# A change to a kernel

A Trainium2 kernel in raw Bass. Each change is traced through the code before it is run; then its result is given, and at the end why.

## The inputs

The reference program's inputs, by name, type and shape:

~~~text
x: float32 [3125, 128]
src: int32 [100000]
dst: int32 [100000]
edge_attr_128: float32 [100000, 128]
edge_type_5: int32 [100000]
edge_weight: float32 [100000]
node_type_3: int32 [3125]
L0_gnn_node_emb: float32 [3, 128]
L0_gnn_W1: float32 [5, 256, 256]
L0_gnn_root1: float32 [256, 256]
L0_gnn_b1: float32 [256]
L0_gnn_W2: float32 [5, 256, 128]
L0_gnn_root2: float32 [256, 128]
L0_gnn_b2: float32 [128]
L0_gnn_W3: float32 [5, 128, 128]
L0_gnn_root3: float32 [128, 128]
L0_gnn_b3: float32 [128]
L1_gnn_W: float32 [128, 128]
L1_gnn_b: float32 [128]
L1_gnn_a: float32 [256]
L1_gnn_ln_w: float32 [128]
L1_gnn_ln_b: float32 [128]
L2_gnn_W: float32 [128, 128]
L2_gnn_b: float32 [128]
L3_gnn_W1: float32 [256, 256]
L3_gnn_b1: float32 [256]
L3_gnn_gamma: float32 [256]
L3_gnn_beta: float32 [256]
L3_gnn_prelu_a: float32 [1]
L3_gnn_W2: float32 [256, 128]
L3_gnn_b2: float32 [128]
~~~

## The kernel

This version passes the check below. Parts that the changes do not touch are left out, as marked.

~~~python
from contextlib import ExitStack
from itertools import count
import numpy as np
import concourse.bass as bass
from concourse import mybir
F32, I32, BF16, F16 = mybir.dt.float32, mybir.dt.int32, mybir.dt.bfloat16, mybir.dt.float16
ALU, ACT, AX = mybir.AluOpType, mybir.ActivationFunctionType, mybir.AxisListType
P = 128
N, E, R = 3125, 100000, 5
TILES = -(-N // P)
NP = TILES * P
CPP = 7
CROWS = -(-E // (P * CPP))
CHUNKS = CROWS * CPP
U = 6
COLS = CHUNKS + U - 1
LEAST, LEAST0 = 3, 25
SPLIT, SPLIT_AT = 3, 32
UH = U // 2
# ... lines 20 to 26 left out
KEYS = D4 * R * TILES
VD = 5
D8 = 8
WPT = P // D8
PAST = 64
AHEAD_OF = 32768
NW = WPT * (TILES - 1)
KW = D8 * TILES
VR = 3
IOTA = 512
TURNED, SPARE = 264, 240
# ... lines 38 to 47 left out
def build(nc, x_nodes, x_t, src_c, dst_c, typ_c, wgt_c, dst_rows, attr, node_type, emb, w1, root1, w2, root2,
          w3, b1r, b2r, emb_parts, gat_w, l2_w, m_w1, m_w2, rows, out):
    ctx = ExitStack()
    with ctx:
# ... lines 52 to 61 left out
        w_tab = dram("w_tab", (NW, P, KW))
# ... lines 63 to 73 left out
        before = sb("before", [P, 32])
# ... lines 75 to 85 left out
        win_tab = sb("win_tab", [1, NW, 4], I32)
        win_base = sb("win_base", [P, NW])
# ... lines 88 to 94 left out
        groups, rest = sb("groups", [1, 32, 4], I32), sb("rest", [1, 32, 4], I32)
# ... lines 96 to 122 left out
        psum = ctx.enter_context(nc.psum_tensor("psum", [P, 8, 512], F32))
# ... lines 124 to 137 left out
        COUNT_SLOTS = 8
# ... lines 139 to 162 left out
        ROWS_AT = NP // 2
        win_first, win_n = side_flat[0:1, ROWS_AT:ROWS_AT + NW], side_flat[0:1, ROWS_AT + NW:ROWS_AT + 2 * NW]
        win_sum = [side_flat[0:1, ROWS_AT + 2 * NW:ROWS_AT + 3 * NW + PADS],
                   hot_r[:, :, :].rearrange("p u n -> p (u n)")[0:1, 0:NW + PADS]]
        WIN_HITS = CPP * NW // 2
        win_hit = xn_flat[0:CROWS, 0:WIN_HITS].bitcast(BF16).rearrange("c (j w) -> c j w", j=CPP)
        win_dn, win_up, win_lo = (xn_flat[:, WIN_HITS + n * NW:WIN_HITS + (n + 1) * NW] for n in range(3))
        WIN_COL = WIN_HITS + 3 * NW
        win_col = xn_flat[:, WIN_COL:WIN_COL + 6 * (NW // P)].rearrange("p (a b) -> p a b", a=6)
        rng_low = xn_flat[0:CROWS, WIN_COL + 6 * (NW // P):WIN_COL + 6 * (NW // P) + CPP]
# ... lines 173 to 204 left out
        s_msg = [[sem(f"s_msg{k}_{q}") for q in range(U)] for k in PASS]
# ... lines 206 to 208 left out
        s_hot = [[sem(f"s_hot{k}_{h}") for h in range(2)] for k in PASS]
        s_one = [sem(f"s_one_{h}") for h in range(2)]
        s_flush = {k: sem(f"s_flush{k}") for k in (2, 3)}
        s_rel_ps, s_rel_t, s_inv_e, s_einv_acc = sem("s_rel_ps"), sem("s_rel_t"), [sem("s_inv_e0"), sem("s_inv_e1")], sem("s_einv_acc")
        s_ht = [sem("s_ht0"), sem("s_ht1")]
        s_y_ps, s_y_ev = [sem("s_y_ps0"), sem("s_y_ps1")], [sem("s_y_ev0"), sem("s_y_ev1")]
        s_y_free, s_y_out = [sem("s_y_free0"), sem("s_y_free1")], [sem("s_y_out0"), sem("s_y_out1")]
        s_key_hot, s_see, s_seen, s_wsum, s_wgone = [
            sem(f"s_{n}") for n in ("key_hot", "see", "seen", "wsum", "wgone")]
        s_w_out, s_ct_out, s_agg_o, s_agg_out = [sem(f"s_{n}") for n in ("w_out", "ct_out", "agg_o", "agg_out")]
        s_win_in, s_dense, s_aggt, s_l2, s_l2_ev = [sem("s_win_in0"), sem("s_win_in1")], sem("s_dense"), sem("s_aggt"), sem("s_l2"), sem("s_l2_ev")
        s_ln_c, s_ln_sq, s_ln_var, s_ln_std = sem("s_ln_c"), sem("s_ln_sq"), sem("s_ln_var"), sem("s_ln_std")
        s_ln = sem("s_ln")
        s_stg, s_tr, s_trev, s_mm, s_mmev = [sem(f"s_{n}") for n in ("stg", "tr", "trev", "mm", "mmev")]
        s_vis, s_vfree, s_win, s_wev, s_heavy_out = [sem(f"s_{n}") for n in ("vis", "vfree", "win", "wev", "heavy_out")]
        s_heavy_in, s_rows_in, s_scaled, s_wide, s_next = [sem(f"s_{n}") for n in ("heavy_in", "rows_in", "scaled", "wide", "next")]
        s_s12, s_diag, s_bc_ps, s_bc = sem("s_s12"), sem("s_diag"), sem("s_bc_ps"), sem("s_bc")
        s_cin, s_cin_done = sem("s_cin"), sem("s_cin_done")
        s_exp, s_max, s_prob, s_prob_free = [sem(f"s_{n}") for n in ("exp", "max", "prob", "prob_free")]
        s_att, s_elu_in, s_elu = sem("s_att"), sem("s_elu_in"), sem("s_elu")
        s_z_out, s_out, s_go = sem("s_z_out"), sem("s_out"), sem("s_go")
        LN_PARTS = (slice(0, TILES // 2), slice(TILES // 2, TILES))
        N_CONST, N_EDGES, N_NODES, N_WEIGHTS = 18, 5, 2, 14
        BLOCKS = TILES // NT5
        def bounded(x, lo, hi, why):
            return nc.s_assert_within(x, lo, hi, skip_runtime_bounds_check_because=why)
        numbers = count(1)
        def loaded(eng, row, signed=(), most=None):
            at = [eng.alloc_register(name=f"row{next(numbers)}") for _ in range(4)]
            eng.load(at, row)
            got = []
            for n, r in enumerate(at):
                if n in signed:
                    got.append(eng.snap(r, min_val=-MOST, max_val=MOST))
                else:
                    kept = eng.alloc_register(name=f"kept{next(numbers)}")
                    eng.reg_alu(kept, r, MASK, op=ALU.bitwise_and)
                    got.append(eng.snap(kept, min_val=0, max_val=MOST if most is None else most[n]))
                    eng.free_register(kept)
            for r in at:
                eng.free_register(r)
            return got
        def tile_ranges(eng, D, of=groups):
            at = slice(D, D + 1) if type(D) is int else bass.ds(D, 1)
            return loaded(eng, of[0:1, at, :].rearrange("a b c -> a (b c)"), signed=(CHUNK,))
        def tile_range(eng, what, D, of=groups):
            return tile_ranges(eng, D, of)[what]
        def window_steps(eng, D):
            if type(D) is int:
                return D * WN // TILES, (D + 1) * WN // TILES
            return eng.snap(D * WN // TILES), eng.snap((D + 1) * WN // TILES)
        def by_relation(t):
            return t.rearrange("p (b e d) -> p b e d", b=WBLOCKS, e=R)
        P0, P1, CHUNK, LAST = range(4)
        MOST, MASK = CHUNKS * NW, 0xFFFFF
        def first_chunk(eng, c):
            return nc.s_assert_within(eng.snap(c), 0, COLS - U, skip_runtime_bounds_check_because="a group's chunks are among those of the edges")
        def alone(eng):
            eng.wait_ge(s_const, N_CONST + 2)
# ... lines 268 to 278 stand in the diff
            return window_of(eng, n + last + D)
# ... lines 280 to 289 stand in the diff
        w_in = [h1_t[:, slot, :].rearrange("p (w n) -> p w n", w=WPT) for slot in range(2)]
        block = ctx.enter_context(nc.Block())
        @block.sync
        def _(sp):
            sp.dma_start(rng_rows[:, :, :], dst_rows).then_inc(s_edges, 16)
            for to, of in ((dst_i, dst_c), (src_i, src_c), (typ_i, typ_c), (edge_f[:, WGT, :], wgt_c)):
                sp.dma_start(to[:, :], of).then_inc(s_edges, 16)
            sp.dma_start(h0_t[:, 0, :], x_t).then_inc(s_nodes, 16)
            sp.dma_start(type_i[:, :], node_type[0:1, :].broadcast_to([SPLIT_ROWS, NP])).then_inc(s_nodes, 16)
            for to, of in ((w1_s, w1), (r1_s, root1), (w2_s, w2), (r2_s, root2), (mw1_s, m_w1), (mw2_s, m_w2)):
                sp.dma_start(to[:, :, :], of).then_inc(s_weights, 16)
            for to, of in ((w3_s, w3), (emb_s, emb), (emb_p, emb_parts), (b1_s, b1r), (b2_s, b2r), (gw_s, gat_w), (l2w_s, l2_w)):
                sp.dma_start(to[:, :], of).then_inc(s_weights, 16)
            sp.dma_start(row_s[:, :], rows[0:1, :].broadcast_to([P, ROW_ALL])).then_inc(s_weights, 16)
            y1_tiles = y1_tab.rearrange("(t n r) f -> t n (r f)", n=P, r=R)
            for D in range(TILES):
                if D % 3 == 0 and D:
                    j = D // 3 - 1
                    sp.wait_ge(s_wev, j * WPB + (2 + WPB))
                    sp.wait_ge(s_heavy_out, 16 * (2 + j))
                    sp.dma_start(heavy_tab[:, :, j, :].rearrange("t p n -> p t n"),
                                 heavy_out[:, (j % 2) * (HW * TILES // WBLOCKS):(j % 2 + 1) * (HW * TILES // WBLOCKS)]
                                 .rearrange("p (t n) -> p t n", t=TILES)).then_inc(s_heavy_out, 16)
                sp.wait_ge(s_y1_ev, D + 1)
                sp.dma_start(y1_tiles[D], y_s[:, :]).then_inc(s_y1_out, 16)
                sp.wait_ge(s_y1_out, D * 16 + 16)
                sp.sem_inc(s_y1_free, 1)
            sp.wait_ge(s_tables, TAB_INVERSE)
            sp.dma_start(inv_rows.rearrange("t r i d -> (t r) i d"), inv_p[:, :, :]).then_inc(s_inv_out, 16)
            sp.wait_ge(s_inv_out, 16)
            def load_inv(D, n):
                for i in range(SPLIT):
                    for q in range(U):
                        at = i * SPLIT_AT + q * R
                        sp.dma_start(inv_b[at:at + R, bass.ds(D % 2, 1), q * P:(q + 1) * P].rearrange("r o d -> r (o d)"),
                                     inv_rows[bass.ds(D, 1), :, i, :].rearrange("o r d -> (o r) d")).then_inc(s_inv_bc, 16)
                sp.wait_ge(s_inv_bc, n * (SPLIT * U * 16) + SPLIT * U * 16)
                sp.sem_inc(s_inv_in, 1)
            def load_heavy(t, slot, n):
                if type(n) is not int or n:
                    sp.sem_inc(s_go, 1)
                    sp.wait_ge(s_heavy_in, n * 16)
                    sp.sem_inc(s_go, 1)
                sp.dma_start(heavy_r[:, bass.ds(slot, 1), :].rearrange("p o n -> p (o n)"),
                             heavy_tab[bass.ds(t, 1), :, :, :].rearrange("o p b n -> (o p) (b n)")).then_inc(s_heavy_in, 16)
            def load_rows(table, t, width, slot, n):
                if type(n) is not int or n:
                    sp.sem_inc(s_go, 1)
                    sp.wait_ge(s_rows_in, n * 16)
                    sp.sem_inc(s_go, 1)
                sp.dma_start(table_r[:, bass.ds(slot, R * width)],
                             table.rearrange("(t n r) f -> t n (r f)", n=P, r=R)[bass.ds(t, 1)].rearrange("o n f -> (o n) f"))\
                    .then_inc(s_rows_in, 16)
            def store_messages(k, table, D, n):
                sp.wait_ge(s_y_ev[k], n + 2)
                sp.dma_start(table.rearrange("(t n r) f -> t n (r f)", n=P, r=R)[bass.ds(D, 1)]
# ... lines 346 to 380 left out
            def store_heavy_counts(t):
                slot = t % 2 if type(t) is int else sp.snap(t % 2)
# ... lines 383 to 399 left out
            def attr_group(k, p, chunk):
                c0 = first_chunk(sp, p * U + chunk)
                for q in range(U):
                    sp.wait_ge(s_free[k], p * U + (q + 1))
                    sp.dma_start(msg_r[:, q, P:2 * P], attr[bass.ds((c0 + q) * P, P), :]).then_inc(s_attr[q], 16)
            def attr_tile(D, other_rows):
# ... lines 406 to 409 left out
                if other_rows is not None:
# ... lines 411 to 419 left out
            def load_counts(D):
                slot = D % 2 if type(D) is int else sp.snap(D % 2)
# ... lines 422 to 433 left out
            _, _, chunk0, n0 = tile_ranges(sp, 0)
# ... lines 435 to 458 left out
        def _(pool):
# ... lines 460 to 479 left out
            iota_to(chunk_dn[:, :], [[-1, CPP]], base=CHUNKS, channel_multiplier=-CPP)
# ... lines 481 to 497 left out
            iota_to(win_lo, [[D8, NW]], base=P)
            iota_to(win_base[:, :], [[KW, NW]], base=P * TILES)
            def gather(k, table, width, of=rest, last=TILES - 1):
                end = tile_range(pool, P1, last, of)
                with pool.Fori(1, end) as p:
                    freed = pool.snap(p * U)
                    for q in range(U):
                        if q % UH == 0:
                            pool.wait_ge(s_free[k], freed + (q + UH))
                            pool.wait_ge(s_idx[k], freed + (q + UH))
# ... lines 508 to 511 left out
                            ).then_inc(s_msg[k][q], 16)
            pool.wait_ge(s_tables, TAB_GROUPS)
            pool.wait_ge(s_win, WN)
            pool.wait_ge(s_y1_out, TILES * 16)
            gather(0, y1_tab, D0)
            pool.wait_ge(s_y_out[0], TILES * 16)
            gather(1, y2_tab, D1)
            pool.wait_ge(s_y_out[1], TILES * 16)
            gather(2, y3_tab, D1)
            pool.wait_ge(s_z_out, 16)
            gather(3, x_tab, P, groups, 0)
        @block.scalar
        def _(act):
            act.wait_ge(s_emb_ps, 1)
            nc.scalar.copy(h0_t[:, 1, :], ps_flat[:, 0:NP]).then_inc(s_h0, 1)
            act.wait_ge(s_h0, 1)
            act.wait_ge(s_nodes, N_NODES * 16)
            def stage_input(D):
                nc.scalar.copy(stage[:, 0, 0, :], h0_t[:, 0, bass.ds(D * P, P)]).then_inc(s_stage1, 1)
            def table_out(D):
                act.wait_ge(s_y1_ps, D + 1)
                act.wait_ge(s_y1_free, D + 1)
                nc.scalar.copy(y_s[:, :], ps_flat[:, 0:R * D0]).then_inc(s_y1_ev, 1)
            def counts_by_place(D):
                act.wait_ge(s_cps, D + 1)
                act.wait_ge(s_csum, D + 1)
                nc.scalar.copy(cnt_g[:, :, :], psum[0:U * R, 4:6, 0:UH * P]).then_inc(s_cev, 1)
            heavy_w = heavy_out.rearrange("p (s t r c d) -> p s c d r t", s=2, t=TILES, r=R, c=WPB)
            def window_out(w):
                act.wait_ge(s_win, w + 1)
                act.wait_ge(s_heavy_out, act.snap(w // WPB) * 16 + 16)
                nc.scalar.copy(heavy_w[:, bass.ds(act.snap(w // WPB % 2), 1), bass.ds(act.snap(w % WPB), 1), :, :, :]
                               .rearrange("p s c d r t -> p (s c d) r t"),
                               psum[:, bass.ds(act.snap(w % 2 * 4 + 3), 1), 0:KEYS].rearrange("p o (d r t) -> p (o d) r t", d=D4, r=R))\
                    .then_inc(s_wev, 1)
            def windows_out(D):
                w0, w1 = window_steps(act, D)
                with act.Fori(w0, w1) as w:
                    window_out(w)
            stage_input(0)
            with act.Fori(0, TILES - 1) as D:
                table_out(D)
                stage_input(D + 1)
                counts_by_place(D)
                windows_out(D)
            table_out(TILES - 1)
            counts_by_place(TILES - 1)
            windows_out(TILES - 1)
            act.wait_ge(s_tables, TAB_GROUPS)
            n_heavy, n_rest = tile_range(act, LAST, 0), groups_of_rest(act)
            def first_rows(k, of, D, tab):
                c0 = first_chunk(act, tile_range(act, CHUNK, D, tab) + U)
                for q in range(U):
                    nc.scalar.copy(idx_r[:, q:q + 1], of[:, q:q + COLS - U + 1][:, bass.ds(c0, 1)]).then_inc(s_idx[k], 1)
            def next_row(k, of, c0, before16, q):
                alone(act)
# ... lines 568 to 574 stand in the diff
                act.wait_ge(s_ct_out, n * 16 + 16)
                nc.scalar.copy(cw_s.rearrange("p (s d) -> p d s", d=D8), win_ps.rearrange("p (d s) -> p d s", d=D8))
                nc.scalar.copy(ct_s, count_ps).then_inc(s_wgone, 1)
                act.wait_ge(s_wgone, n + 2)
                act.sem_inc(s_go, 1)
                act.dma_start(w_tab[bass.ds(w, 1), :, :].rearrange("o p n -> (o p) n"), cw_s).then_inc(s_w_out, 16)
                act.dma_start(count_tab.rearrange("n (s l) -> (n s) l", l=P)[bass.ds(w * KW + P * TILES, KW), :]
                              .rearrange("(b j) l -> j b l", b=2), ct_s).then_inc(s_ct_out, 16)
            def plain_ones(b, h):
                alone(act)
                act.wait_ge(s_hot[2][h], b + 1)
                nc.scalar.activation(one_r[:, h * UH:(h + 1) * UH, :], hot_r[:, h * UH:(h + 1) * UH, :], ACT.Sign).then_inc(s_one[h], 1)
            def one_group(k, of, b, D, chunk):
                before16 = act.snap(b * 16)
                c0 = None if chunk is None else first_chunk(act, (b + 1) * U + chunk)
                x = in_pass(act, k, b, D, n_rest)
                for q in range(U):
                    if k == 2 and q % UH == 0:
# ... lines 593 to 599 stand in the diff
                    with act.Fori(first, last) as b:
                        one_group(k, of, b, D, chunk)
                    one_group(k, of, last, D, tile_range(act, CHUNK, D + 1, rest) if ahead else None)
                    if table is not None:
                        table(D - 1)
                    if extra is not None:
                        extra(D, last)
                    flush(D)
                first_rows(k, of, begin, rest)
                tile(begin)
                with act.Fori(begin + 1, TILES - 1) as D:
                    tile(D)
                tile(TILES - 1, ahead=False)
                if table is not None:
                    table(TILES - 1)
            def all_gathered(k, n):
                for q in range(U):
                    act.wait_ge(s_msg[k][q], n * 16)
                    act.sem_inc(s_go, 1)
            def hidden0(sums):
                nc.scalar.activation(stage[:, 0, :, :], sums, ACT.Relu)
                return sums
            def light0(D):
                alone(act)
                act.wait_ge(s_sums[0], D)
                sums = hidden0(psum[:, bass.ds(D % 2, 1), 0:D0].rearrange("p o (h f) -> p (o h) f", h=2))
                nc.scalar.activation(h1_t[:, :, bass.ds(D * P, P)], sums, ACT.Relu).then_inc(s_ht[0], 1)
            def heavy0():
                act.wait_ge(s_sums[0], TILES)
                nc.scalar.copy(heavy_c[:, 0, :], psum[:, 3, D0:D0 + P])
                sums = hidden0(psum[:, 3, 0:D0].rearrange("p (h f) -> p h f", h=2))
                nc.scalar.activation(h1_t[:, :, 0:P], sums, ACT.Relu).then_inc(s_ht[0], 1)
            def table0(n):
                act.wait_ge(s_y_free[0], n + 1)
                act.wait_ge(s_y_ps[0], n + 1)
                nc.scalar.copy(y_s[:, 0:R * D1], ps_flat[:, 2048:2048 + R * D1]).then_inc(s_y_ev[0], 1)
            def light_table0(D):
                if type(D) is not int or D > 0:
                    table0(D - 1)
            def hidden1(D):
                alone(act)
                act.wait_ge(s_sums[1], D + 1)
                nc.scalar.activation(stage[:, 0, 0, :], psum[:, bass.ds(D % 2, 1), 0:P].rearrange("p o f -> p (o f)"), ACT.Relu)\
                    .then_inc(s_ht[1], 1)
            def heavy1():
                act.wait_ge(s_sums[1], 1)
                nc.scalar.activation(stage[:, 0, 0, :], psum[:, 0, 0:P], ACT.Relu).then_inc(s_ht[1], 1)
            def heavy_counts_out(t):
                slot = t % 2 if type(t) is int else act.snap(t % 2)
                act.wait_ge(s_win, t + (WN + 1))
                act.wait_ge(s_heavy_out, t * 16 + 16 * (1 + WBLOCKS))
                nc.scalar.copy(heavy_c[:, bass.ds(slot, 1), :], psum[:, bass.ds(slot, 1), P:2 * P]).then_inc(s_wev, 1)
            def table1(D):
                act.wait_ge(s_y_free[1], D + 1)
                act.wait_ge(s_y_ps[1], D + 1)
                nc.scalar.copy(y_s[:, 0:R * D1], ps_flat[:, 3072:3072 + R * D1])
# ... lines 656 to 658 left out
            def extra1(D, last):
                window_out_of_psum(extra(act, D, last, n_rest))
            def hidden2(D):
                alone(act)
                act.wait_ge(s_sums[2], D)
                act.wait_ge(s_agg_out, D * 16 - 16) if type(D) is not int or D > 1 else None
# ... lines 665 to 682 left out
            with act.Fori(0, more) as i:
                x = window_of(act, i + done)
                window_out_of_psum(x)
# ... lines 686 to 747 left out
            n_ahead = act.snap((n_heavy + (AHEAD_OF - 1)) % AHEAD_OF)
            first_rows(3, src_i, 0, groups)
            def rows_share(D):
                with act.Fori(share(act, n_ahead, D), share(act, n_ahead, D + 1)) as b:
                    c0, before16 = first_chunk(act, (b + 1) * U + chunk0), act.snap(b * 16)
                    for q in range(U):
                        next_row(3, src_i, c0, before16, q)
# ... lines 755 to 779 left out
        def _(dve):
# ... lines 781 to 790 left out
            for at, n, lo, hi in ((0, TILES, tile_lo, tile_hi), (2, WN, wlo, whi)):
# ... lines 792 to 797 left out
                for m, chunk in enumerate((chunk_dn, chunk_up)):
                    then(V.tensor_tensor(out=rng_b[:, 0:n, :], in0=rng_a[:, 0:n, :],
                                         in1=chunk[:, None, :].broadcast_to(by), op=ALU.mult))
                    then(V.tensor_reduce(out=rng_key[:, at + m, 0:n], in_=rng_b[:, 0:n, :], op=ALU.max, axis=AX.X))
# ... lines 802 to 829 left out
            for j in range(CPP):
                for far, chunk in ((win_dn, chunk_dn), (win_up, chunk_up)):
                    last = V.scalar_tensor_tensor(out=far[0:CROWS, :], in0=win_hit[:, j, :], scalar=chunk[:, j:j + 1], in1=far[0:CROWS, :],
# ... lines 833 to 847 left out
            then(V.tensor_scalar(out=col(4), in0=col(2), scalar1=-1.0, scalar2=float(CHUNKS), op0=ALU.mult, op1=ALU.add))
            then(V.tensor_scalar(out=least_n, in0=pcol[0:TILES, :], scalar1=0.0, scalar2=float(LEAST0 - LEAST), op0=ALU.is_equal, op1=ALU.mult))
            then(V.tensor_scalar(out=least_n, in0=least_n, scalar1=float(LEAST), scalar2=None, op0=ALU.add))
            then(V.tensor_scalar(out=most_first, in0=least_n, scalar1=float(-U), scalar2=float(CHUNKS), op0=ALU.mult, op1=ALU.add))
            then(V.tensor_tensor(out=col(0), in0=col(4), in1=most_first, op=ALU.min))
            then(V.tensor_tensor(out=col(5), in0=col(3), in1=col(0), op=ALU.subtract))
            then(V.tensor_scalar(out=col(6), in0=col(5), scalar1=(U - 1) / 2.0, scalar2=1.0 / U, op0=ALU.add, op1=ALU.mult))
            then(V.tensor_scalar(out=col(7), in0=col(6), scalar1=ROUND, scalar2=None, op0=ALU.add))
            then(V.tensor_scalar(out=col(1), in0=col(7), scalar1=-ROUND, scalar2=least_n, op0=ALU.add, op1=ALU.max))
            wcol = lambda c: rng_wcol[:, c:c + 1]
            V.tensor_reduce(out=wcol(2), in_=psum[0:WN, 7, 2 * P:2 * P + CROWS], op=ALU.max, axis=AX.X)
            then(V.tensor_reduce(out=wcol(3), in_=psum[0:WN, 7, 3 * P:3 * P + CROWS], op=ALU.max, axis=AX.X))
            then(V.tensor_scalar(out=wcol(4), in0=wcol(2), scalar1=-1.0, scalar2=float(CHUNKS), op0=ALU.mult, op1=ALU.add))
            then(V.tensor_scalar(out=wcol(0), in0=wcol(4), scalar1=float(CHUNKS - 1), scalar2=None, op0=ALU.min))
            then(V.tensor_tensor(out=wcol(5), in0=wcol(3), in1=wcol(0), op=ALU.subtract))
            then(V.tensor_scalar(out=wcol(1), in0=wcol(5), scalar1=1.0, scalar2=None, op0=ALU.max))
            dve.sem_inc(s_rng_col, 1)
            dve.wait_ge(s_first_ps, FIRST_ROWS)
            then(V.tensor_copy(rng_row[:, 0:6, 0:32], psum[0:1, 6, 0:192].rearrange("p (a b) -> p a b", a=6)))
            def ranges(to, first, n, before, size, size_of=slice(0, TILES)):
                V.tensor_scalar(out=to[:, size_of, P0], in0=before, scalar1=1.0, scalar2=None, op0=ALU.add)
                then(V.scalar_tensor_tensor(out=to[:, size_of, P1], in0=before, scalar=1.0, in1=n, op0=ALU.add, op1=ALU.add))
                V.tensor_tensor(out=to[:, size_of, LAST], in0=before, in1=n, op=ALU.add)
                then(V.tensor_scalar(out=rng_row[:, 6, size_of], in0=before, scalar1=float(-size), scalar2=float(-size), op0=ALU.mult, op1=ALU.add))
                then(V.tensor_tensor(out=to[:, size_of, CHUNK], in0=rng_row[:, 6, size_of], in1=first, op=ALU.add))
            r_first, r_n, r_before, r_after = (rng_row[:, n, 0:TILES] for n in (0, 1, 2, 7))
            ranges(groups, r_first, r_n, r_before, U)
            then(V.tensor_scalar(out=r_after, in0=r_before, scalar1=rng_row[:, 1, 0:1], scalar2=None, op0=ALU.subtract))
            ranges(rest, r_first, r_n, r_after, U)
            ranges(windows, *(rng_row[:, n, 0:WN] for n in (3, 4, 5)), 1, slice(0, WN))
            dve.sem_inc(s_tables, 1)
            V.memset(win_sum[0], 0.0)
            V.memset(win_sum[1], 0.0)
            wincol = lambda c: win_col[:, c, :]
            blocks = lambda bank: psum[:, bank, 0:NW].rearrange("p (b c) -> p b c", c=P)[:, :, 0:CROWS]
            dve.wait_ge(s_rng_t, 2)
            V.tensor_reduce(out=wincol(2), in_=blocks(4), op=ALU.max, axis=AX.X)
            then(V.tensor_reduce(out=wincol(3), in_=blocks(5), op=ALU.max, axis=AX.X))
            then(V.tensor_scalar(out=wincol(4), in0=wincol(2), scalar1=-1.0, scalar2=float(CHUNKS), op0=ALU.mult, op1=ALU.add))
            then(V.tensor_scalar(out=wincol(0), in0=wincol(4), scalar1=float(CHUNKS - 1), scalar2=None, op0=ALU.min))
            then(V.tensor_tensor(out=wincol(5), in0=wincol(3), in1=wincol(0), op=ALU.subtract))
            then(V.tensor_scalar(out=wincol(4), in0=wincol(5), scalar1=1.0, scalar2=1.0, op0=ALU.max, op1=ALU.add))
            then(V.tensor_scalar(out=wincol(5), in0=wincol(4), scalar1=1.0 / VR, scalar2=ROUND, op0=ALU.mult, op1=ALU.add))
            then(V.tensor_scalar(out=wincol(1), in0=wincol(5), scalar1=-ROUND, scalar2=None, op0=ALU.add))
            dve.sem_inc(s_rng_col, 1)
            dve.wait_ge(s_first_ps, FIRST_WINDOWS)
            for to, bank in ((win_first, 4), (win_n, 5)):
                V.tensor_copy(to[:, 0:NW - TURNED], psum[0:1, bank, TURNED:NW])
                last = V.tensor_copy(to[:, NW - TURNED:NW], psum[0:1, bank, 0:TURNED])
            then(last)
            then(V.tensor_copy(win_sum[0][:, PADS:], win_n))
            upto = 0
            for e in range(9):
                back = PADS - 2 ** e
                then(V.tensor_tensor(out=win_sum[1 - upto][:, PADS:], in0=win_sum[upto][:, PADS:],
                                     in1=win_sum[upto][:, back:back + NW], op=ALU.add))
                upto = 1 - upto
# ... lines 905 to 911 stand in the diff
                c0 = first_chunk(dve, p * U + chunk)
                dve.wait_ge(s_hot[k][1], p)
                last = V.tensor_scalar(out=edge_g[:, DST, :], in0=edge_f[:, DST, bass.ds(c0, U)],
                                       scalar1=tile_lo[:, bass.ds(D, 1)], scalar2=None, op0=ALU.subtract)
                if k == 0:
                    last = V.tensor_copy(rel_g[:, :, 0:U * R], rel_hot[:, bass.ds(c0, U), :].rearrange("p u r -> p (u r)")
                                         [:, None, :].broadcast_to([P, SPLIT, U * R]))
                if plane is not None:
                    last = V.tensor_copy(edge_g[:, plane, :], edge_f[:, plane, bass.ds(c0, U)])
                last.then_inc(s_cols[k], 1)
                dve.wait_ge(s_cols[k], p)
                return c0
            def halves():
                return [(h, slice(h * UH, h * UH + UH)) for h in range(2)]
            def scaled_hots(k, half, plane):
                for q in range(half.start, half.stop):
                    last = V.tensor_scalar(out=hot_r[:, q, :], in0=iota[:, 0:P], scalar1=edge_g[:, DST, q:q + 1],
# ... lines 929 to 935 stand in the diff
                    c = bounded(dve.snap(v * VR + behind), 0, COLS - VR, "a window's chunks are among those of the edges")
                    of = lambda plane, n: edge_f[:, plane, bass.ds(c, VR)][:, :, None].broadcast_to([P, VR, n])
                    to = lambda n: iota[:, None, 0:n].broadcast_to([P, VR, n])
                    alone(dve)
                    dve.wait_ge(s_seen, v)
                    V.scalar_tensor_tensor(out=key_b, in0=of(KEY, KW), scalar=win_base[:, bass.ds(w, 1)], in1=to(KW),
                                           op0=ALU.subtract, op1=ALU.is_equal).then_inc(s_key_hot, 1)
                    V.tensor_tensor(out=low_f, in0=to(P), in1=of(LOW, P), op=ALU.is_equal)
                    V.tensor_tensor(out=low_b, in0=to(P), in1=of(LOW, P), op=ALU.is_equal)
                    alone(dve)
                    dve.wait_ge(s_key_hot, v)
                    V.tensor_tensor(out=weighted_f, in0=key_b, in1=of(WGT, KW), op=ALU.mult).then_inc(s_see, 1)
            dve.wait_ge(s_first_ps, FIRST_EMBW)
            then(V.tensor_copy(w1e_rest[:, :], ps_flat[0:SPLIT_ROWS, 0:R * D0]))
            then(V.tensor_copy(w1e[:, :], w1e_rest[:, :]))
            for i in range(1, SPLIT):
                for j in range(i, SPLIT):
                    part = slice(j * SPLIT_AT, (j + 1) * SPLIT_AT)
                    last = V.tensor_tensor(out=w1e_rest[part, :], in0=w1e_rest[part, :], in1=w1e[part, :], op=ALU.subtract)
                then(last)
                for j in range(i, SPLIT):
                    part = slice(j * SPLIT_AT, (j + 1) * SPLIT_AT)
                    last = V.tensor_copy(w1e[part, :], w1e_rest[part, :])
                then(last)
            dve.sem_inc(s_tables, 1)
            with dve.Fori(0, TILES) as D:
                p0, p1, chunk = tile_ranges(dve, D)[:3]
                with dve.Fori(p0, p1) as p:
                    c0 = first_chunk(dve, p * U + chunk)
                    alone(dve)
                    dve.wait_ge(s_cfree, p)
                    slot = bounded(dve.snap(p % COUNT_SLOTS), 0, COUNT_SLOTS - 1, "it is a remainder")
                    V.scalar_tensor_tensor(out=count_r[:, bass.ds(slot, 1), :].rearrange("p o (u n) -> p (o u) n", u=U),
                                           in0=edge_f[:, DST, bass.ds(c0, U)][:, :, None].broadcast_to([P, U, P]), scalar=tile_lo[:, bass.ds(D, 1)],
                                           in1=iota[:, None, 0:P].broadcast_to([P, U, P]), op0=ALU.subtract, op1=ALU.is_equal)\
                        .then_inc(s_counting, 1)
                w0, w1 = window_steps(dve, D)
                with dve.Fori(w0, w1) as w:
                    v0, v1, off = tile_ranges(dve, w, windows)[:3]
                    with dve.Fori(v0, v1) as v:
                        c = bounded(dve.snap(v + off), 0, COLS - 1, "a block's chunks are among those of the edges")
                        slot = bounded(dve.snap(v % VD), 0, VD - 1, "it is a remainder")
                        alone(dve)
                        dve.wait_ge(s_vfree, v)
                        V.tensor_scalar(out=visit_r[:, bass.ds(slot, 1), 0:P].rearrange("p o n -> p (o n)"), in0=iota_h[:, 0:P],
                                        scalar1=low_src[:, bass.ds(c, 1)], scalar2=None, op0=ALU.is_equal)
                        V.tensor_scalar(out=visit_r[:, bass.ds(slot, 1), P:P + KEYS].rearrange("p o n -> p (o n)"), in0=iota_h[:, 0:KEYS],
                                        scalar1=wbase[:, bass.ds(w, 1)], scalar2=key_f[:, bass.ds(c, 1)], op0=ALU.add, op1=ALU.is_equal)\
                            .then_inc(s_vis, 1)
            dve.wait_ge(s_win, WN)
            V.memset(edge_f[:, INV, :], 0.0)
            dve.wait_ge(s_csum, TILES + 1)
            then(V.tensor_copy(cnt[:, :, :], psum[:, 6, 0:TILES * R].rearrange("p (t r) -> p t r", r=R)))
            then(V.tensor_reduce(out=inv_tot[:, :], in_=cnt[:, :, :], op=ALU.add, axis=AX.X))
            then(V.tensor_scalar(out=inv_tot[:, :], in0=inv_tot[:, :], scalar1=1.0, scalar2=None, op0=ALU.max))
            then(V.tensor_scalar(out=cnt[:, :, :], in0=cnt[:, :, :], scalar1=1.0, scalar2=None, op0=ALU.max))
# ... lines 992 to 1016 left out
            with dve.Fori(1, TILES) as D:
                p0, p1, chunk = tile_ranges(dve, D, rest)[:3]
                with dve.Fori(p0, p1) as p:
                    c0 = group_columns(0, D, p, chunk)
# ... lines 1021 to 1035 left out
                    V.tensor_tensor(out=edge_f[:, INV, bass.ds(c0, U)], in0=edge_f[:, INV, bass.ds(c0, U)],
# ... lines 1037 to 1086 left out
            def layer_norm(n, x, to, sq, width, meanwhile=None):
# ... lines 1088 to 1093 left out
                if meanwhile is not None:
# ... lines 1095 to 1129 left out
            def larger(D, slot, h):
                dve.wait_ge(s_prob_free, D * PARTS + (h + 1))
                if type(D) is not int:
# ... lines 1133 to 1135 left out
            def times_counts(D, slot, h):
                if h == 0:
                    dve.wait_ge(s_cin_done, D + 1)
                    if type(D) is not int:
                        dve.sem_inc(s_go, 1)
                dve.wait_ge(s_exp, D * PARTS + (h + 1))
                if type(D) is not int:
# ... lines 1143 to 1201 left out
        def _(pe):
# ... lines 1203 to 1205 left out
            def close(to, done=None):
                last = T.matmul(to, zeros_b[:, 0:P], zeros_b[:, 0:to.shape[-1]], start=False, stop=True)
                if done is not None:
# ... lines 1209 to 1223 left out
            for n, (of, by) in enumerate(((0, ident), (1, ident), (1, before))):
                T.matmul(psum[0:1, 6, 32 * n:32 * n + 32], rng_col[:, of:of + 1], by[0:TILES, 0:32], start=True, stop=True)
                last = T.matmul(psum[0:1, 6, 32 * n + 96:32 * n + 128], rng_wcol[:, of:of + 1], by[0:WN, 0:WN],
# ... lines 1227 to 1229 left out
            for i, far in enumerate((win_dn, win_up)):
                for b in range(NW // P):
                    last = T.transpose(psum[:, 4 + i, b * P:b * P + CROWS], far[0:CROWS, b * P:(b + 1) * P], ident[0:CROWS, 0:CROWS])
# ... lines 1233 to 1238 left out
            for i in range(2):
                for b in range(NW // P):
# ... lines 1241 to 1245 left out
            def sum_counts(D):
                pe.wait_ge(s_cev, D + 1)
                for q in range(U):
                    last = T.matmul(psum[:, 6, bass.ds(D * R, R)], cnt_g[:, q // UH, q % UH * P:q % UH * P + P],
                                    ident[0:U * R, q * R:(q + 1) * R], start=q == 0, stop=q == U - 1)
                last.then_inc(s_csum, 1)
            def first_table(D):
# ... lines 1253 to 1259 left out
                if type(D) is not int:
                    sum_counts(D - 1)
                for h in range(2):
                    T.matmul(psum[0:U * R, 4 + h, 0:UH * P], zeros_b[:, 0:U * R], zeros_b[:, 0:UH * P], start=True, stop=False)
                with pe.Fori(p0, p1) as p:
                    c0, slot = first_chunk(pe, p * U + chunk), pe.snap(p % COUNT_SLOTS)
                    alone(pe)
                    pe.wait_ge(s_counting, p)
                    for h in range(2):
                        last = T.matmul(psum[0:U * R, 4 + h, 0:UH * P],
                                        rel_hot[:, bass.ds(c0, U), :].rearrange("p u r -> p (u r)"),
                                        count_r[:, bass.ds(slot, 1), h * UH * P:(h + 1) * UH * P].rearrange("p o n -> p (o n)"),
                                        start=False, stop=False)
                    last.then_inc(s_cfree, 1)
                for h in range(2):
                    last = T.matmul(psum[0:U * R, 4 + h, 0:UH * P], zeros_b[:, 0:U * R], zeros_b[:, 0:UH * P],
# ... lines 1276 to 1278 left out
                with pe.Fori(w0, w1) as w:
                    v0, v1 = tile_ranges(pe, w, windows)[:2]
                    window = psum[:, bass.ds(pe.snap(w % 2 * 4 + 3), 1), 0:KEYS].rearrange("p o n -> p (o n)")
                    alone(pe)
                    pe.wait_ge(s_wev, w + 1)
                    clear(window)
                    with pe.Fori(v0, v1) as v:
                        slot = bounded(pe.snap(v % VD), 0, VD - 1, "it is a remainder")
                        T.matmul(window, zeros_b[:, 0:P], zeros_b[:, 0:KEYS], start=False, stop=False)
                        pe.wait_ge(s_vis, v)
                        T.matmul(window, visit_r[:, bass.ds(slot, 1), 0:P].rearrange("p o n -> p (o n)"),
                                 visit_r[:, bass.ds(slot, 1), P:P + KEYS].rearrange("p o n -> p (o n)"),
                                 start=False, stop=False).then_inc(s_vfree, 1)
                    close(window, s_win)
# ... lines 1293 to 1306 left out
            def inverse_counts(p, slot):
                alone(pe)
                pe.wait_ge(s_rel_t, p)
                for h in range(2):
                    T.matmul(psum[:, 6 + h, 0:UH * P], rel_t[:, :],
                             inv_b[:, bass.ds(slot, 1), h * UH * P:(h + 1) * UH * P].rearrange("p o n -> p (o n)"),
                             start=True, stop=True).then_inc(s_inv_e[h], 1)
            def window_sums(x):
                v0, v1, _ = window_visits(pe, x)
# ... lines 1316 to 1318 left out
                with pe.Fori(v0, v1) as v:
# ... lines 1320 to 1327 left out
            def group_sums(k, p, D, slot, chunk_sums, first=False, last=False):
# ... lines 1329 to 1335 left out
                for q in range(U):
                    if q % UH == 0:
                        pe.wait_ge((s_one if k == 2 else s_hot[k])[q // UH], p if k == 2 else after)
# ... lines 1339 to 1342 left out
                    if k == 0 and q == UH:
# ... lines 1344 to 1347 left out
            def gathering(k, start, chunk_sums, stop, between=None, after=None):
                def tile(D, slot):
                    first, _, _, last = tile_ranges(pe, D, rest)
                    start(D, slot)
                    group_sums(k, first, D, slot, chunk_sums, first=True)
                    if between is not None:
# ... lines 1354 to 1357 left out
                    if after is not None:
# ... lines 1359 to 1383 left out
            def table_rows(k, D, at, n_src, weights, width):
                pe.wait_ge(s_ht[k], D + 1)
                pe.wait_ge(s_y_ev[k], D + 1)
                for lo in range(0, width, 512):
                    cols = slice(lo, min(width, lo + 512))
                    for h in range(n_src):
                        last = T.matmul(ps_flat[:, at + lo:at + cols.stop], stage[:, 0, h, :], weights(h, cols),
# ... lines 1391 to 1405 left out
            def heavy_sums1(evicted, slot, to=None):
                pe.wait_ge(s_y_ev[0], evicted)
                for r in range(R):
                    last = T.matmul(heavy_acc(2) if to is None else to, y_s[:, r * P:(r + 1) * P], heavy(slot, r), start=False, stop=False)
# ... lines 1410 to 1412 left out
            def between0(D):
                if type(D) is not int:
                    table2(D - 2)
                heavy_sums0(D - 1, pe.snap((D - 1) % 2) if type(D) is not int else 0)
            def after0(D, last):
                if type(D) is not int:
# ... lines 1419 to 1452 left out
            def table3(D):
                table_rows(1, D, 3072, 1, lambda h, cols: w3_s[:, cols], 6 * D1)
                heavy_counts(D, D % 2 if type(D) is int else pe.snap(D % 2))
# ... lines 1456 to 1461 left out
            def start2(D, slot):
                pe.wait_ge(s_flush[2], D - 1 if type(D) is not int else 1)
# ... lines 1464 to 1482 left out
            gathering(2, start2, chunk2, stop2,
                      lambda D: heavy_sums2(D - 1, pe.snap((D - 1) % 2) if type(D) is not int else 0))
# ... lines 1485 to 1491 left out
            def dense(k, n_src, weights, at, width):
# ... lines 1493 to 1499 left out
                def multiply(b):
                    pe.wait_ge(s_trev, k * BLOCKS + b + 1)
                    pe.wait_ge(s_mmev, k * BLOCKS + b + 1)
                    for j in range(NT5):
                        for h in range(n_src):
                            lo = (j * n_src + h) * P
                            last = T.matmul(ps_flat[:, at + j * width:at + (j + 1) * width], y_s[:, lo:lo + P], weights(h),
# ... lines 1507 to 1545 left out
            def new_x(n, D, slot):
                to = psum[:, 4 + slot, 0:P]
                pe.wait_ge(s_aggt, n)
                if type(n) is not int or n > 2:
# ... lines 1550 to 1566 left out
            with pe.Fori(1, WIDE // 2) as t:
                for slot in range(2):
                    D = pe.snap(t * 2 + (slot + 1))
                    prior = bounded(pe.snap(D - 1), 1, WIDE, "D is at least 3 here")
# ... lines 1571 to 1581 left out
def kernel(x, src, dst, edge_attr_128, edge_type_5, edge_weight, node_type_3, L0_gnn_node_emb, L0_gnn_W1, L0_gnn_root1,
# ... lines 1583 to 1601 left out
    dst_all = np.concatenate([A(dst), np.full(CHUNKS * P - E, PAD_NODE, A(dst).dtype)])
# ... lines 1603 to 1624 left out
~~~

## The check

Each version is built for the chip and then run in the instruction-level simulator with its race detector on. The run must end, and the outputs must be finite and agree with the reference within bounds. A version can fail by a data race, a semaphore race, a deadlock, NaN or inf, wrong values, a read of memory that it has not written, or a refusal by the build. The simulator fills memory that was never written with NaN and refuses most reads of bytes that still belong to an earlier tile.

## Change 1, to the kernel above

~~~diff
--- before.py
+++ after.py
@@ -268,11 +268,11 @@
         def groups_of_rest(eng):
             return tile_range(eng, LAST, TILES - 1, rest)
         def window_of(eng, x):
-            x = bounded(eng.snap((x + (AHEAD_OF - 1)) % AHEAD_OF), 0, PAST * NW, "it counts groups of the passes")
-            past = eng.snap((x // NW + (PAST - 1)) // PAST)
-            over = bounded(eng.snap((x + (AHEAD_OF - (NW - 1))) % AHEAD_OF * past), 0, PAST * NW, "it is how far x lies past the last window")
-            slot = bounded(eng.snap(x - over), 0, NW - 1, "the last window comes again where x is past it")
-            return x, over, slot, bounded(eng.snap((slot + TURNED) % NW), 0, NW - 1, "it is a remainder")
+            x = bounded(eng.snap(x - 1), 0, PAST * NW, "it counts groups of the passes")
+            slot = eng.alloc_register(name=f"slot{next(numbers)}")
+            eng.reg_alu(slot, x, NW - 1, op=ALU.min)
+            slot = eng.snap(slot, min_val=0, max_val=NW - 1)
+            return x, bounded(eng.snap(x - slot), 0, PAST * NW, "it is how far x lies past the last window"), slot
         def in_pass(eng, k, p, D, n):
             return window_of(eng, p if k == 0 else n + p + (D - 1) if k == 1 else n * 2 + p + WIDE)
         def extra(eng, D, last, n):
@@ -280,10 +280,13 @@
         def left_over(eng, n):
             return eng.snap(n * 3 + (WIDE + 1)), eng.snap(n * -3 + (NW - WIDE))
         def window_visits(eng, x):
-            at, over, slot, _ = x
-            v0, v1, c0, n_last = loaded(eng, win_tab[0:1, bass.ds(slot, 1), :].rearrange("a b c -> a (b c)"),
-                                        most=(MOST, MOST, CHUNKS, CHUNKS))
-            return eng.snap(v0 + over * n_last), eng.snap(v1 + over * n_last), c0
+            at, over, slot = x
+            v0, n, c0, last = loaded(eng, win_tab[0:1, bass.ds(slot, 1), :].rearrange("a b c -> a (b c)"),
+                                     most=(MOST, CHUNKS, CHUNKS, CHUNKS))
+            v0 = eng.snap(v0 + over * last)
+            return v0, eng.snap(v0 + n), c0
+        def window_at(eng, slot):
+            return bounded(eng.snap((slot + TURNED) % NW), 0, NW - 1, "it is a remainder")
         def share(eng, n, D):
             return eng.snap(n * (D - 1) // WIDE + 1, min_val=1, max_val=MOST)
         win_ps, count_ps = psum[:, 2, 0:KW], psum[0:TURN, 2, 2 * P:4 * P].rearrange("p (b n) -> p b n", b=2)
@@ -568,7 +571,7 @@
                 act.wait_ge(s_msg[k][q], before16)
                 nc.scalar.copy(idx_r[:, q:q + 1], of[:, q:q + COLS - U + 1][:, bass.ds(c0, 1)]).then_inc(s_idx[k], 1)
             def window_out_of_psum(x):
-                n, _, _, w = x
+                n, w = x[0], window_at(act, x[2])
                 alone(act)
                 act.wait_ge(s_wsum, n + 1)
                 act.wait_ge(s_w_out, n * 16 + 16)
@@ -593,7 +596,8 @@
                         plain_ones(b, q // UH)
                     if chunk is not None:
                         next_row(k, of, c0, before16, q)
-                window_out_of_psum(x)
+                    if q == UH - 1:
+                        window_out_of_psum(x)
             def gathering(k, of, flush, table=None, extra=None, begin=1):
                 def tile(D, ahead=True):
                     first, _, chunk, last = tile_ranges(act, D, rest)
@@ -905,7 +909,7 @@
             visited = win_sum[upto][:, PADS:]
             V.scalar_tensor_tensor(out=win_tab[:, :, 0], in0=visited, scalar=1.0, in1=win_n, op0=ALU.add, op1=ALU.subtract)
             V.tensor_copy(win_tab[:, :, 3], win_n[:, NW - 1:NW].broadcast_to([1, NW]))
-            V.tensor_scalar(out=win_tab[:, :, 1], in0=visited, scalar1=1.0, scalar2=None, op0=ALU.add)
+            V.tensor_copy(win_tab[:, :, 1], win_n)
             then(V.tensor_copy(win_tab[:, :, 2], win_first))
             dve.sem_inc(s_tables, 1)
             def group_columns(k, D, p, chunk, plane=None):
@@ -929,7 +933,7 @@
                                            scalar2=edge_g[:, plane, q:q + 1], op0=ALU.is_equal, op1=ALU.mult)
                 return last
             def window_hots(x):
-                w = x[3]
+                w = window_at(dve, x[2])
                 v0, v1, c0 = window_visits(dve, x)
                 behind = dve.snap(c0 - v0 * VR)
                 with dve.Fori(v0, v1) as v:
~~~

### Trace

1. Hunks in order.
 - `window_of`: x, over and slot are now formed with `reg_alu(..., op=ALU.min)` and a subtraction, in one new register. The tuple shrinks from four entries to three.
 - `window_visits`: column 1 of `win_tab` is read as a count n, and v1 becomes v0 + n. `window_at` is new and turns the slot by TURNED.
 - `window_out_of_psum`: w comes from `window_at(act, x[2])`.
 - `one_group` on ScalarE: `window_out_of_psum(x)` moves from after the q loop to q == 2. It touches bank 2, s_wsum, s_wgone, s_w_out, s_ct_out, cw_s and ct_s.
 - VectorE: `win_tab[:, :, 1]` becomes a copy of `win_n`.
 - `window_hots`: w comes from `window_at(dve, x[2])`.

2. Constants. TILES = 25, WPT = 16, NW = 384, KW = 200, CHUNKS = 784, U = 6, UH = 3, PAST*NW = 24576.

3. Does the new slot equal the old one? Argument 1: old x = (1 + 32767) % 32768 = 0, past = (0 + 63)//64 = 0, over 0, slot 0. New: x = 0, min(0, 383) = 0, over 0. Argument 200: both give x = 199, over 0, slot 199. Argument 384: x = 383, old past 0, slot 383; new min is 383, over 0. Argument 385: old x = 384, past = (1 + 63)//64 = 1, over = (384 + 32385) % 32768 = 1, slot 383. New: slot 383, over 1. At x = 24576, old past is 127//64 = 1 and over 24193, and the new form agrees. The index arithmetic is unchanged over the whole bounded range.

4. Can x - 1 go negative? In pass 0, p begins at P0 = before + 1, which is 1 for the first group. In pass 1, n + p + (D-1) with p ≥ 1 and D ≥ 1 is at least 1. `left_over` starts at n*3 + WIDE + 1. So x ≥ 0 at run time. A static lower bound below zero is narrowed by `bounded(..., 0, PAST * NW, ...)`, and signed snapped values already occur in `behind = dve.snap(c0 - v0 * VR)`.

5. Is the register use sound? `slot` is written by `reg_alu`, then becomes a value only through `eng.snap(slot, min_val=0, max_val=NW - 1)`, and the register is not rewritten afterwards. The name is unique through `next(numbers)`. Unlike `loaded`, there is no `free_register`. ScalarE's `gathering` traces `one_group` six times a pass over three passes, plus the extras. Whether that meets a limit cannot be read from the printed lines; the Trainium skill does not say how many registers a sequencer has. The source operand `x` is a snapped value where `loaded` passed a raw register; nothing printed refuses that. Both remain build risks, not findings.

6. Do the visit ranges agree? `win_tab[:, :, 0]` = visited + 1 - win_n. The old column 1 was visited + 1, and the new v1 = v0 + n = visited + 1 - win_n + win_n, the same number. With visited = 5 and n = 2: v0 = 4, v1 = 6 both ways. Past the last window, old v1 + over*n_last equals the new (v0 + over*last) + n. With over = 3 and last = 2 both give 10 and 12. The column 3 source, `win_n[:, NW - 1:NW]`, is unchanged. The new maximum for n, CHUNKS, covers it, since one window visits at most 784/3 rounded up plus one.

7. Is the new copy legal and fed? `win_n` is [1, 384] fp32 in SBUF on partition 0, written by two `tensor_copy` pieces ended with `then(last)`, and read since by `then(V.tensor_copy(win_sum[0][:, PADS:], win_n))`. The target is an int32 slice of the same shape with step 4, just like the column 3 write. The four columns are disjoint, so the neighbours do not overlap. `dve.sem_inc(s_tables, 1)` follows the `then` on column 2. The removed instruction was unfenced in the same way, between the same neighbours. A VectorE queue is strict FIFO, but completion of the earlier three before the increment depends on `then`, whose body is left out. It has the same placement as columns 0 and 3.

8. Does every reader of the tuple fit? `window_out_of_psum` takes x[0] and x[2]; `window_hots` takes x[2]; `window_visits` unpacks three; PE's `window_sums` uses `v0, v1, _ = window_visits(pe, x)`, still three results. Omitted lines that index x[3] cannot be seen.
 Turned slot: slot 0 gives 264, slot 119 gives 383, slot 120 gives 0, slot 383 gives 263, all below 384, as the old fourth entry did.

9. Now the moved drain. Passes 0 and 1, group b: ScalarE runs `next_row` for q = 0, 1, 2, then waits s_wsum ≥ n + 1, s_w_out ≥ 16n + 16 and s_ct_out ≥ 16n + 16, then runs `next_row` for q = 3, 4, 5. Could PE's window sum need those later rows? They load idx_r for group b + 1. The messages of group b came from indices written during b - 1, or by `first_rows`. The PE waits on s_hot there, which VectorE supplies. So group b on PE needs nothing from the second half of ScalarE's group b, and no cycle closes through `next_row`, whether the window comes first or last in the PE's group.

10. Pass 2 is tighter. `plain_ones(b, 1)` now follows the drain in ScalarE order, and PE's second half has `pe.wait_ge((s_one if k == 2 else s_hot[k])[q // UH], p ...)`. For b = 1, ScalarE does `plain_ones(1, 0)` making s_one[0] = 1, then waits for s_wsum. If PE sums window x only after its wait on s_one[1] ≥ 1, both halt forever. If PE sums it before q = 3, s_wsum rises, ScalarE drains, and s_one[1] becomes 1. The call of `window_sums` in `group_sums` lies in the lines left out: seven before `for q in range(U)`, four inside it and four after `if k == 0 and q == UH:`. The order on VectorE between `window_hots` and the second-half hots is hidden too. VectorE's second-half hots for group b wait for PE progress on b - 1, so that part alone makes no cycle. The cycle stays possible and unshown.

11. Memory under the move. Bank 2 is read by ScalarE only after s_wsum ≥ n + 1, and s_wgone is raised by the last of the two copies. cw_s and ct_s are rewritten only after s_w_out and s_ct_out reach the full multiple of 16, and the two DMAs start only after `act.wait_ge(s_wgone, n + 2)`. None of those guards depended on the position in the q loop. idx_r columns 3 to 5 are still guarded by s_msg[k][q] ≥ 16b, and hot_r's second half by s_hot[2][1] ≥ b + 1. A later drain in the same pass keeps its order, so semaphore counts meet the same increments. `alone(act)` opens both neighbours of the moved call.

12. Weighing. The arithmetic and table changes are exact rewrites. First among possible failures is a hang in pass 2 through s_one[1] and s_wsum, if PE's window follows its second-half wait; next is a build refusal over the unfreed registers or the `reg_alu` operand. No printed line shows either one. The riskiest new access is the earlier read of bank 2, closed by `act.wait_ge(s_wsum, n + 1)`. The forecast is a pass, with moderate confidence.

Verdict before the run: it passes the check (chance of passing: 66 in 100).

### Result

The version was refused by the build.

~~~text
negative_wait: it waits on a semaphore against a negative constant, or a register that may be negative, for which a chip waits for ever: leave such a wait out: ['DVE_DVE_window_hots_fori_5500_i_snap_5509', 'DVE_DVE_window_hots_fori_5720_i_snap_5729', 'DVE_DVE_window_hots_fori_5829_i_snap_5838', 'DVE_DVE_window_hots_fori_5970_i_snap_5979', 'DVE_DVE_window_hot
loaded_wait: it waits on a semaphore against a value that is loaded from memory and that nothing bounds; a chip waits for ever on a negative one: load it with value_load(min_val=, max_val=), which asserts them, or wait against max(value, 0): ['DVE_DVE_window_hots_fori_5500_i_snap_5509', 'DVE_DVE_window_hots_fori_5720_i_snap_5729', 'DVE_DVE_window_hots_fori_5829_i_snap_5838', 'DVE_DVE_window_hots_fori_5970_i_snap_5979', 'DVE_DVE_window_hot
~~~

## Trying a fix

The message, cut at its end, names waits in `window_hots` on VectorE, `dve.wait_ge(s_seen, v)` and `dve.wait_ge(s_key_hot, v)`. There v starts at `v0 + over * last`. The loaded v0 and last are masked in `loaded`, so the sign hangs on over. Change 1 forms it as `x - slot`, from `x - 1`. At run time x is at least 0 and slot at most x, but likely the check takes no such proof from `bounded`, which skips the runtime check. The old `% AHEAD_OF` forms could not be negative. A repair must make over non-negative by an operation: the mask of `loaded` does, exactly, since over stays below 32768. `x - 1` likely is the same slip, feeding `act.wait_ge(s_wsum, n + 1)`; its remainder comes back. Mending `window_of` serves all engines.

~~~diff
--- before.py
+++ after.py
@@ -269,9 +269,14 @@
             return tile_range(eng, LAST, TILES - 1, rest)
         def window_of(eng, x):
-            x = bounded(eng.snap(x - 1), 0, PAST * NW, "it counts groups of the passes")
-            slot = eng.alloc_register(name=f"slot{next(numbers)}")
-            eng.reg_alu(slot, x, NW - 1, op=ALU.min)
-            slot = eng.snap(slot, min_val=0, max_val=NW - 1)
-            return x, bounded(eng.snap(x - slot), 0, PAST * NW, "it is how far x lies past the last window"), slot
+            x = bounded(eng.snap((x + (AHEAD_OF - 1)) % AHEAD_OF), 0, PAST * NW, "it counts groups of the passes")
+            least = eng.alloc_register(name=f"slot{next(numbers)}")
+            eng.reg_alu(least, x, NW - 1, op=ALU.min)
+            slot = eng.snap(least, min_val=0, max_val=NW - 1)
+            eng.free_register(least)
+            past = eng.alloc_register(name=f"past{next(numbers)}")
+            eng.reg_alu(past, eng.snap(x - slot), AHEAD_OF - 1, op=ALU.bitwise_and)
+            over = eng.snap(past, min_val=0, max_val=PAST * NW)
+            eng.free_register(past)
+            return x, over, slot
         def in_pass(eng, k, p, D, n):
             return window_of(eng, p if k == 0 else n + p + (D - 1) if k == 1 else n * 2 + p + WIDE)
~~~

The mask bounds over to 0 to 32767 whatever the check knows of `ALU.min`, and the kernel that passes waits on masked loads already. x again has its former remainder form. Values at run time are unchanged. Both scratch registers are freed after their snap, as `loaded` does, though the snapped values may still press on the register count. The refusal may also have hidden the possible hang in pass 2 from the moved drain. A pass is more likely than not. Chance of passing: 77 in 100.

The patched version passed the check.

The run confirms that `window_of` was the place; the patched version was not run on a chip. The values at run time are the same with and without the patch, and by the trace's step 4 and the try they were never negative. So the patch only quiets the check: it makes the lower bound plain to it and mends no wrong wait. It gives up the `x - 1` form, but "is the same slip" does not hold for the wait named: by ranges `x - 1` is at least -1, so `n + 1` is at least 0. "A repair must make over non-negative" is too strong: the message also allows a wait "against max(value, 0)", in `window_hots`.

## Why change 1 failed

The rule comes from the message: no wait against a register that may be negative, or against a loaded value that nothing bounds. By ranges alone, `x - slot` reaches down to -383, because the link between the two is lost. The kernel before the change formed `over` as `% AHEAD_OF * past`, a remainder times a nonnegative factor, and its loaded words were masked, as they still are in change 1.

On a chip. The build refuses this version, so no program exists and nothing reaches a chip.

The trace in hindsight. Step 4 asked only whether `x - 1` goes negative, and took it that a low bound is narrowed by `bounded(..., 0, PAST * NW, ...)`. It leaned on `behind`, but that snap only forms a chunk index and is no wait value. Step 3 rightly showed equal values; step 12 then treated an exact rewrite as sufficient. Step 6 recomputed `v0` and `v1` without following them into the two waits of `window_hots`.

The printed code showed three signs: a masked load multiplied by a difference of two ranged values, a bound declared with its runtime check skipped, and the loss of the `%` that had kept `over` nonnegative. The message's wait rule had to be known as well. Step 5 looked for build risks in register count and operand form, neither of which the printed message reports; the patched version keeps a `reg_alu` with a snapped operand, adds another, and passes. Step 12 ranked only the hang and those two risks, so its forecast of a pass left out the fault that the build reported. The hang suspected in step 10 is absent as far as the patched version shows: it keeps the moved drain and passes, though that is evidence from the simulator only.

To carry over. When a remainder is replaced by a subtraction in address or count arithmetic, follow the result into every semaphore wait and check that its lower bound survives when operands are treated as independent ranges. A declared bound whose runtime check is skipped did not suffice here; the patched version, with a bitwise mask on the difference and the remainder restored for `x`, passed.
